# A change to a kernel

A Trainium2 kernel in raw Bass. Each change is traced through the code before it is run; then its result is given, and at the end why.

## The inputs

From the reference program:

~~~python
kernel_name = 'mk_adj_resnorm_d1_adj_r2_20b569'
_drawn_inputs = setup_inputs
def setup_inputs(seed: int=0):
    np.random.seed(seed)
    _w = jnp.asarray
    def _rec_inputs():
        import jax
        import jax.numpy as jnp
        _gk = jax.random.key(seed)
        x = 0.0002141 + 1 * jax.random.normal(jax.random.fold_in(_gk, 1), (8192, 128), jnp.float32)
        _a = jax.random.bernoulli(jax.random.fold_in(_gk, 2), 0.000976562, (8192, 8192))
        _a = jnp.logical_or(_a, jnp.swapaxes(_a, -1, -2))
        _a = jnp.logical_or(_a, jnp.eye(8192, dtype=bool))
        adj = _a.astype(jnp.int32)
        return (x, adj)
    x, adj = _rec_inputs()
    def _L0_gnn_setup():
        import jax, jax.numpy as jnp
        import numpy as np
        N, IN_DIM, OUT_DIM, K = (3072, 128, 32, 4)
        NEG_SLOPE = 0.2
        key = jax.random.key(seed)
        k1, k2, k3, k4 = jax.random.split(key, 4)
        h = jax.random.normal(k1, (N, IN_DIM), dtype=jnp.float32)
        adj = jax.random.randint(k2, (N, N), 0, 2, dtype=jnp.int32)
        W = jax.random.normal(k3, (OUT_DIM * K, IN_DIM), dtype=jnp.float32) * (1.414 / np.sqrt(IN_DIM))
        a = jax.random.normal(k4, (K, 2 * OUT_DIM), dtype=jnp.float32) * (1.414 / np.sqrt(OUT_DIM))
        return {'h': h, 'adj': adj, 'W': W, 'a': a}
    _L0_gnn_all = _L0_gnn_setup()
    _L0_gnn_in = {k: v for k, v in _L0_gnn_all.items() if k in ('W', 'a')}
    del _L0_gnn_all
    return {'x': x, 'adj': adj, 'L0_gnn_W': _L0_gnn_in['W'], 'L0_gnn_a': _L0_gnn_in['a']}
def setup_inputs(seed=0):
    import zlib
    import numpy as np
    out = dict(_drawn_inputs(seed))
    spreads = {}
    factors = {}
    for name, (base, spread) in spreads.items():
        noise = np.random.default_rng([zlib.crc32(name.encode()), seed]).standard_normal(out[name].shape)
        drawn = base * np.exp(spread * noise) if base else spread * noise
        out[name] = jnp.asarray(drawn.astype(out[name].dtype))
    for name, factor in factors.items():
        out[name] = (out[name] * factor).astype(out[name].dtype)
    return out
~~~

## The kernel

This version passes the check below. Lines that stand in the diff are not repeated here, as marked.

~~~python
from contextlib import ExitStack
import concourse.bass as bass
from concourse import mybir
def gat_layernorm(nc, x, adj, W, a, out):
    fp32, bf16, fp16, i32 = mybir.dt.float32, mybir.dt.bfloat16, mybir.dt.float16, mybir.dt.int32
    u8, i8, fp8 = mybir.dt.uint8, mybir.dt.int8, mybir.dt.float8e4
    ALU = mybir.AluOpType
    ACT = mybir.ActivationFunctionType
    AX = mybir.AxisListType
    P = 128
    N, D_IN = x.shape
    HEADS, D_OUT = a.shape[0], a.shape[1] // 2
    D_ALL = HEADS * D_OUT
    SLOPE, EPS = 0.2, 1e-5
    STEEP = 2.0 ** 40
    EXPONENT_BITS = 0x7F800000
    TINY = 1e-37
    ONES = 0x01010101
    U, E = 2, 2
    IB = U * E
    ROWS = IB * P
# ... lines 22 to 29 stand in the diff
    NS = 4
    NL = 2
    WORDS = ROWS * IB // 4
    HC = D_OUT + 1
    BP, FP = 3, 2
    BC, FC = BP * HC, FP * HC
    CH = BC + FC
    CHUNKS = IB * HEADS
    PER_BANK = 512 // CH
# ... lines 39 to 44 stand in the diff
    ctx = ExitStack()
    with ctx:
        def sb(name, shape, dt):
            return ctx.enter_context(nc.sbuf_tensor(name, shape, dt))
        def sem(name):
            return ctx.enter_context(nc.semaphore(name))
        G_words = sb("G", [P, JB, HEADS * BC], bf16)
        G = G_words[:, :, :].rearrange("p j (h s c) -> p j h s c", h=HEADS, s=BP)
        F = sb("F", [P, JB, HEADS, FP, HC], fp16)
        s_all = sb("s_all", [P, 2, HEADS, ROWS], fp32)
        adj_t = sb("adj_t", [P, NA, IB, ROWS], i32)
        edge = sb("edge", [P, N8, IB, ROWS], i8)
        step = sb("step", [P, NS, HEADS, WORDS], i32)
        rest = sb("rest", [P, NL, HEADS, WORDS], i32)
        xr = sb("xr", [P, 2, IB, D_IN], fp32)
        res, y = xr[:, 0], xr[:, 1]
        edge16 = edge[:, :, :, :].bitcast(bf16)
        step_u8, step_f8, rest_f8 = (
            t[:, :, :, :].bitcast(dt).rearrange("p n h (u i e) -> p n h u i e", u=U, e=E)
            for t, dt in ((step, u8), (step, fp8), (rest, fp8)))
        S_words = step[:, :, :, :].rearrange("p n h w -> p (n h w)").bitcast(fp32)
        w_sb, identf, proj = S_words[:, 0:D_IN], S_words[:, D_IN:D_IN + P], S_words[:, D_IN + P:D_IN + P + PC]
# ... lines 67 to 75 stand in the diff
        d_part = sb("d_part", [P, HEADS], fp32)
        d_max = sb("d_max", [P, HEADS], fp32)
        wh_part = sb("wh_part", [P, 2 * XT], fp32)
# ... lines 79 to 90 stand in the diff
        mv = sb("mv", [P, IB, 2], fp32)
        rstd = sb("rstd", [P, IB], fp32)
# ... lines 93 to 101 stand in the diff
        sT = nc.dram_tensor("sT_scratch", [HEADS, N], fp32, kind="Internal").ap()
        x_v = x.rearrange("(t u p e) f -> t p u e f", u=U, p=P, e=E)
# ... lines 104 to 132 stand in the diff
        act_compared = sem("act_compared")
        quad_past = sem("quad_past")
        pool_compared = sem("pool_compared")
        step_set = sem("step_set")
        rest_set = sem("rest_set")
        rest_done = sem("rest_done")
        acc_done = sem("acc_done")
        acc_act = sem("acc_act")
        res_loaded = sem("res_loaded")
        var_set = sem("var_set")
        rstd_set = sem("rstd_set")
        shift_set = sem("shift_set")
        y_set = sem("y_set")
        stored = sem("stored")
        dve_chain = sem("dve_chain")
        def chunks_of(b):
# ... lines 149 to 154 stand in the diff
        LEAD = 4
        SCALED = 14
        def done(n):
            return n + LEAD
# ... lines 159 to 194 stand in the diff
                sync.wait_ge(y_set, done(g + 1))
# ... lines 196 to 212 stand in the diff
            store_rows(GROUPS - 2)
            load_rows(GROUPS - 1)
            store_rows(GROUPS - 1)
# ... lines 216 to 226 stand in the diff
            nc.gpsimd.affine_select(out=identb[:, :], in_=identb[:, :], compare_op=ALU.not_equal, fill=1.0,
# ... lines 228 to 243 stand in the diff
                    pool.wait_ge(transposed, k - N8 + 1)
                nc.gpsimd.tensor_scalar(edge[:, k % N8], adj_t[:, k % NA], 1.0, -1.0, ALU.min, ALU.max).then_inc(edge_set, 1)
            def inverse_deviation(g):
                pool.wait_ge(var_set, done(g + 1))
# ... lines 248 to 256 stand in the diff
                for q in range(QUADS):
                    k = quad_no(g, q)
                    if k > 1:
                        pool.wait_ge(quad_past, k - 1)
                    if POOL_TILES:
                        if k >= NS:
                            pool.wait_ge(rest_done, k - NS + 1)
                        for n, h in POOL_TILES:
                            last = nc.gpsimd.tensor_scalar(step_u8[:, k % NS, h, n // E, :, n % E], s_all[:, g % 2, h],
                                                           STEEP, d_steep[:, q * IB + n, h:h + 1], ALU.mult, ALU.add)
                        last.then_inc(pool_compared, 1)
                    if k + N8 < GROUPS * QUADS:
                        take_edges(k + N8)
                    if q == 11 and g > 0:
                        inverse_deviation(g - 1)
            inverse_deviation(GROUPS - 1)
        @block.scalar
# ... lines 274 to 312 stand in the diff
                    n_ch = chunks_of(b)
                    act.wait_ge(acc_done, at(act, g * BANKS + b + 1))
                    nc.scalar.copy(late[:, b * USED:b * USED + n_ch * CH], acc[b][:, 0:n_ch * CH]).then_inc(acc_act, 1)
            def normalise(g):
                act.wait_ge(shift_set, g + 1)
                for b in range(IB):
                    last = nc.scalar.activation(y[:, b], y[:, b], ACT.Identity, scale=rstd[:, b:b + 1],
                                                bias=shift[:, b:b + 1])
                last.then_inc(y_set, 1)
            def group(g, n, first=False):
                act.wait_ge(s_loaded[n], 8 * (g + 2 - n))
                for q in range(QUADS):
                    if not first or q >= NS:
                        act.wait_ge(rest_done, at(act, quad_no(g, q) - NS + 1))
                    for b, h in ACT_TILES:
                        last = nc.scalar.activation(step_u8[:, q % NS, h, b // E, :, b % E], s_all[:, n, h], ACT.Sigmoid,
                                                    scale=STEEP, bias=d_steep[:, q * IB + b, h:h + 1])
                    last.then_inc(act_compared, 1)
                    if q == 1 and not first:
# ... lines 332 to 337 stand in the diff
                group(g, 1)
                group(g + 1, 0)
            group(GROUPS - 1, 1)
            take_sums(GROUPS - 1)
            normalise(GROUPS - 1)
        @block.vector
        def _(dve):
            links = [0]
            def link(ins):
# ... lines 347 to 418 stand in the diff
                    dve.wait_ge(s_loaded[n], 8 * (g + 2 - n))
                dve.wait_ge(transposed, nth)
                for b, h in DVE_TILES:
                    nc.vector.scalar_tensor_tensor(step_u8[:, q % NS, h, b // E, :, b % E], s_all[:, n, h],
                                                   d_neg[:, q * IB + b, h:h + 1], edgeT8[q % 2][:, b // E, :, b % E],
                                                   ALU.is_ge, ALU.logical_and)
                dve.wait_ge(act_compared, nth)
                dve.wait_ge(pool_compared, nth)
                nc.vector.scalar_tensor_tensor(step[:, q % NS, 0:HEADS - 1], edgeT[q % 2][:, 0:HEADS - 1], ONES,
                                               step[:, q % NS, 0:HEADS - 1], ALU.bitwise_and, ALU.bitwise_and)
                nc.vector.scalar_tensor_tensor(step[:, q % NS, HEADS - 1, 0:WORDS // U], edgeT[q % 2][:, HEADS - 1, 0:WORDS // U],
                                               ONES, step[:, q % NS, HEADS - 1, 0:WORDS // U], ALU.bitwise_and, ALU.bitwise_and
                                               ).then_inc(step_set, 1)
            def take_rest(g, q, waits=True):
                nth = at(dve, quad_no(g, q) + 1)
                dve.wait_ge(step_set, nth)
                if waits:
                    dve.wait_ge(rest_done, at(dve, quad_no(g, q) - NL + 1))
                nc.vector.scalar_tensor_tensor(rest[:, q % NL], step[:, q % NS], ONES, edgeT[q % 2],
                                               ALU.bitwise_xor, ALU.bitwise_and).then_inc(rest_set, 1)
            CHAIN0, CHAIN_STEP = links[0], 10
            def finish(g):
                got = [0]
                def then(ins):
                    got[0] += 1
                    ins.then_inc(dve_chain, 1)
                def wait_last():
                    dve.wait_ge(dve_chain, CHAIN0 + g * CHAIN_STEP + got[0])
                rows = bass.ds(g * IB, IB)
                def per_row(v, width):
                    return v.rearrange("p b h -> p (b h)").unsqueeze(2).to_broadcast([P, CHUNKS, width])
                top, low = acc_sb[:, :, 0:HC], acc_sb[:, :, BC:BC + HC]
                dve.wait_ge(acc_act, done((g + 2) * BANKS))
                nc.vector.tensor_tensor(low, low, acc_sb[:, :, BC + HC:CH], ALU.add)
                then(nc.vector.tensor_tensor(top, top, acc_sb[:, :, HC:2 * HC], ALU.add))
                yield
                wait_last()
                nc.vector.tensor_tensor(low, low, per_row(beta[:, rows, :], HC), ALU.mult)
                then(nc.vector.tensor_tensor(top, top, acc_sb[:, :, 2 * HC:BC], ALU.add))
                yield
                wait_last()
                then(nc.vector.tensor_tensor(top, top, per_row(alpha[:, rows, :], HC), ALU.mult))
                yield
                wait_last()
                then(nc.vector.tensor_tensor(top, top, low, ALU.add))
                yield
                wait_last()
                then(nc.vector.tensor_scalar(rden[:, :, :], top[:, :, D_OUT].rearrange("p (b h) -> p b h", h=HEADS),
                                             TINY, None, ALU.max))
                wait_last()
                then(nc.vector.reciprocal(rden[:, :, :], rden[:, :, :]))
                yield
                wait_last()
                dve.wait_ge(stored, 16 * done(g))
                then(nc.vector.tensor_tensor(y.rearrange("p b (h c) -> p (b h) c", h=HEADS), top[:, :, 0:D_OUT],
                                             per_row(rden[:, :, :], D_OUT), ALU.mult))
                yield
                wait_last()
                dve.wait_ge(res_loaded, 16 * g + 16)
                then(nc.vector.tensor_tensor(y, y, res, ALU.add))
                yield
                wait_last()
                for b in range(IB):
                    last = nc.vector.bn_stats(stats[:, b], y[:, b])
                then(last)
                wait_last()
                yield
                for b in range(IB):
                    last = nc.vector.bn_aggr(mv[:, b], stats[:, b])
                last.then_inc(dve_chain, 1)
                got[0] += 1
                wait_last()
                nc.vector.tensor_scalar(mv[:, :, 1], mv[:, :, 1], EPS, None, ALU.add).then_inc(var_set, 1)
                for _ in range(2):
                    yield
                assert got[0] == CHAIN_STEP
                dve.wait_ge(rstd_set, g + 1)
                nc.vector.scalar_tensor_tensor(shift[:, :], mv[:, :, 0], -1.0, rstd[:, :], ALU.mult, ALU.mult
                                               ).then_inc(shift_set, 1)
            def group(g, n, first=False, last=False):
                closing = iter(()) if first else finish(g - 1)
                for q in range(QUADS):
                    take_step(g, q, n)
                    take_rest(g, q, waits=not first or q >= NL)
                    if q > 0:
                        next(closing, None)
                    dve.sem_inc(quad_past, 1)
                for _ in closing:
                    pass
            group(0, 0, first=True)
            with dve.Fori(0, GROUPS // 2 - 1) as u:
                g = 2 * u + 1
                group(g, 1)
                group(g + 1, 0)
            group(GROUPS - 1, 1, last=True)
            for _ in finish(GROUPS - 1):
# ... lines 515 to 544 stand in the diff
                        last = nc.tensor.transpose(edgeT16[q % 2][:, u, b * P:(b + 1) * P],
                                                   edge16[:, q % N8, b, u * P:(u + 1) * P], identb[:, :])
                last.then_inc(transposed, 1)
            def add_quad(q, matrix, values, width, first, before=None, after=None):
                for k in range(BANKS):
                    if before is not None:
                        before(k)
                    for c in range(k * PER_BANK, k * PER_BANK + chunks_of(k)):
                        b, h = c // HEADS, c % HEADS
                        col = c % PER_BANK * CH + first
                        for n in range(IB):
                            last = nc.tensor.matmul(acc[k][:, col:col + width],
                                                    matrix[:, h, n // E, b * P:(b + 1) * P, n % E],
                                                    values[:, q * IB + n, h].rearrange("p s c -> p (s c)"),
                                                    start=False, stop=False, skip_group_check=True)
                    if after is not None:
                        after(k)
                return last
            def open_bank(g, k):
                pe.wait_ge(acc_act, done(g * BANKS + k + 1))
                nc.tensor.matmul(acc[k][:, USED:USED + 2], identb[:, :], zeros[:, :], start=True, stop=False,
                                 skip_group_check=True)
            def close_bank(k):
                nc.tensor.matmul(acc[k][:, USED:USED + 2], identb[:, :], zeros[:, :], start=False, stop=True,
                                 skip_group_check=True).then_inc(acc_done, 1)
            def group(g):
                for q in range(QUADS):
                    k = quad_no(g, q)
                    pe.wait_ge(step_set, k + 1)
# ... lines 574 to 589 stand in the diff
def kernel(**inputs):
    import numpy as np
    import concourse.bacc as bacc
    from concourse.bass_utils import run_bass_kernel_spmd
    nc = bacc.Bacc("TRN2", target_bir_lowering=False, num_devices=1)
    arrays, args = {}, []
    for name in _INS:
        v = np.ascontiguousarray(inputs[name])
        arrays[f"in_{name}"] = v
        args.append(nc.dram_tensor(f"in_{name}", v.shape, mybir.dt.from_np(v.dtype), kind="ExternalInput").ap())
    shape = inputs["x"].shape
    args.append(nc.dram_tensor("out", shape, mybir.dt.float32, kind="ExternalOutput").ap())
    gat_layernorm(nc, *args)
    r = run_bass_kernel_spmd(nc, [arrays], core_ids=[0])
    return r.results[0]["out"]
~~~

## The check

Each version is built for the chip and then run in the instruction-level simulator with its race detector on. The run must end, and the outputs must be finite and agree with the reference within bounds. A version can fail by a data race, a semaphore race, a deadlock, NaN or inf, wrong values, a read of memory that it has not written, or a refusal by the build. The simulator fills memory that was never written with NaN and refuses most reads of bytes that still belong to an earlier tile.

## Change 1, to the kernel above

~~~diff
--- before.py
+++ after.py
@@ -22,8 +22,6 @@
     GROUPS = N // ROWS
     QUADS = N // ROWS
     JB = N // P
-    TJ = 4
-    NW = 4
     XT = N // ROWS
     NA = 4
     N8 = 2
@@ -39,6 +37,10 @@
     BANKS = -(-CHUNKS // PER_BANK)
     USED = PER_BANK * CH
     PC = D_ALL + 2 * HEADS
+    TJ = 512 // (HEADS * HC)
+    UNITS = -(-JB // TJ)
+    NU = BANKS // 2
+    NX = 4
     DVE_TILES = [(3, 3), (2, 3)]
     POOL_TILES = [(3, 2), (2, 2), (1, 2), (3, 1), (2, 1)]
     ACT_TILES = [(n, h) for n in range(IB) for h in range(HEADS) if (n, h) not in DVE_TILES + POOL_TILES]
@@ -67,9 +69,11 @@
         a_blk = sb("a_blk", [P, 2 * HEADS], fp32)
         identb = sb("identb", [P, P], bf16)
         zeros = sb("zeros", [P, 2], bf16)
-        s_row = S_words[0:HEADS, D_IN + P + PC:D_IN + P + PC + 2 * ROWS].rearrange("p (n r) -> p n r", n=2)
-        sd = sb("sd", [P, JB, 2 * HEADS], fp32)
-        d_steep, d_neg = sd[:, :, 0:HEADS], sd[:, :, HEADS:2 * HEADS]
+        a_col = sb("a_col", [P, 2], fp32)
+        sd = sb("sd", [P, 2, JB, HEADS], fp32)
+        d_steep, d_neg = sd[:, 0], sd[:, 1]
+        x_sb = adj_t[:, :, :, :].rearrange("p n b r -> p (n b r)").bitcast(fp32).rearrange(
+            "p (t b f) -> p t b f", t=XT, b=IB)
         Bv, Fv = (s_all[:, 1, h, 0:JB * HEADS].rearrange("p (j h) -> p j h", h=HEADS) for h in range(2))
         alpha = sb("alpha", [P, JB, HEADS], fp32)
         beta = sb("beta", [P, JB, HEADS], fp32)
@@ -79,12 +83,10 @@
         wh_big = sb("wh_big", [P, 2], fp32)
         sigma = sb("sigma", [P, 2], fp32)
         late = sb("late", [P, CHUNKS * CH], fp32)
-        WIDE = TJ * HEADS * 2 * HC
-        in_S = D_IN + P + PC + 2 * ROWS
-        wide = [part.rearrange("p (t h k c) -> p t h k c", t=TJ, h=HEADS, k=2)
-                for start, words in ((0, late), (in_S, S_words))
-                for part in (words[:, start + n * WIDE:start + (n + 1) * WIDE] for n in range(NW // 2))]
-        xT = late[:, 0:2 * ROWS].rearrange("p (n r) -> p n r", n=2)
+        xT = late[:, 0:NX * ROWS].rearrange("p (n r) -> p n r", n=NX)
+        zs = late[:, 0:JB * HEADS].rearrange("p (j h) -> p j h", h=HEADS)
+        left = late[:, JB * HEADS:JB * HEADS + NU * TJ * HEADS * HC].rearrange("p (n j h c) -> p n j h c", n=NU, h=HEADS, c=HC)
+        s_rows = late[:, NX * ROWS:NX * ROWS + 2 * P].rearrange("p (n r) -> p n r", n=2)
         acc_sb = late[:, :].rearrange("p (k c) -> p k c", c=CH)
         rden = sb("rden", [P, IB, HEADS], fp32)
         stats = sb("stats", [P, IB, 6], fp32)
@@ -93,9 +95,11 @@
         eps_t = sb("eps_t", [P, 1], fp32)
         shift = sb("shift", [P, IB], fp32)
         half_t = sb("half_t", [P, IB], fp32)
-        Wh = G_words[:, :, :].bitcast(fp32)[:, :, 0:D_ALL]
+        Wh = G_words[:, :, :].bitcast(fp32)[:, :, 0:HEADS * HC].rearrange("p j (h c) -> p j h c", h=HEADS)
         bank = [ctx.enter_context(nc.psum_tensor(f"bank{n}", [P, 512], fp32)) for n in range(8)]
-        acc, tr, sp = bank[0:BANKS], bank[BANKS:8], bank[BANKS - 2:BANKS]
+        acc, tr = bank[0:BANKS], bank[BANKS:8]
+        wide_G, wide_F = ([acc[2 * n + k][:, 0:TJ * HEADS * HC].rearrange("p (j h c) -> p j h c", h=HEADS, c=HC)
+                           for n in range(NU)] for k in range(2))
         edgeT16 = [t[:, :].bitcast(bf16).rearrange("p (u i) -> p u i", u=U) for t in tr]
         edgeT8 = [t[:, :].bitcast(i8).rearrange("p (u i e) -> p u i e", u=U, e=E) for t in tr]
         edgeT = [t[:, :].bitcast(i32).unsqueeze(1).to_broadcast([P, HEADS, WORDS]) for t in tr]
@@ -104,29 +108,36 @@
         o_v = out.rearrange("(t u p e) f -> t p u e f", u=U, p=P, e=E)
         adj_v = adj.rearrange("(g u p e) (q n) -> g q p u e n", u=U, p=P, e=E, n=ROWS)
         sT_v = sT.rearrange("h (t n) -> t h n", n=ROWS)
+        sT_rows = sT.rearrange("h (n j p) -> n j h p", n=2, p=P)
         def blocks(t):
             return t.rearrange("p (u e) f -> p u e f", u=U)
         consts_set = sem("consts_set")
         w_loaded = sem("w_loaded")
-        x_loaded = [sem(f"x_loaded{n}") for n in range(2)]
+        a_set = sem("a_set")
+        x_loaded = [sem(f"x_loaded{n}") for n in range(XT)]
         xT_psum = sem("xT_psum")
         xT_copied = sem("xT_copied")
         wT_psum = sem("wT_psum")
         proj_set = sem("proj_set")
         wh_psum = sem("wh_psum")
         wh_copied = sem("wh_copied")
+        sd_copied = sem("sd_copied")
+        sT_psum = sem("sT_psum")
         s_copied = sem("s_copied")
         s_stored = sem("s_stored")
         s_loaded = [sem(f"s_loaded{n}") for n in range(2)]
         d_part_set = sem("d_part_set")
         d_max_set = sem("d_max_set")
         args_set = sem("args_set")
+        d_set = sem("d_set")
         exps_set = sem("exps_set")
         wide_set = sem("wide_set")
-        part_set = sem("part_set")
+        G0_set = sem("G0_set")
+        F0_set = sem("F0_set")
+        left_set = sem("left_set")
+        G1_set = sem("G1_set")
+        G2_set = sem("G2_set")
         f_set = sem("f_set")
-        rest1_set = sem("rest1_set")
-        rest2_set = sem("rest2_set")
         adj_loaded = [sem(f"adj_loaded{n}") for n in range(NA)]
         edge_set = sem("edge_set")
         transposed = sem("transposed")
@@ -149,6 +160,8 @@
             return min(PER_BANK, CHUNKS - b * PER_BANK)
         def quad_no(g, q):
             return g * QUADS + q
+        def unit(m):
+            return slice(m * TJ, min(m * TJ + TJ, JB))
         def at(eng, n):
             return n if isinstance(n, int) else eng.snap(n)
         block = ctx.enter_context(nc.Block())
@@ -159,36 +172,21 @@
         @block.sync
         def _(sync):
             sync.sem_inc(stored, 16 * LEAD)
-            sync.sem_inc(s_stored, 16 * LEAD)
             sync.dma_start(w_sb, W[:, :]).then_inc(w_loaded, 16)
-            sync.wait_ge(consts_set, 1)
-            for h in range(HEADS):
-                for side in range(2):
-                    sync.dma_start(a_blk[h * D_OUT:(h + 1) * D_OUT, side * HEADS + h:side * HEADS + h + 1],
-                                   a[h:h + 1, side * D_OUT:(side + 1) * D_OUT].rearrange("o n -> n o")
-                                   ).then_inc(w_loaded, 16)
-            def x_tile(t, n, waits):
-                if waits:
-                    sync.wait_ge(xT_psum, t - 1)
-                sync.dma_start(blocks(xr[:, n]), x_v[t]).then_inc(x_loaded[n], 16)
-            def s_store(t, n):
-                sync.wait_ge(s_copied, done(t + 1))
-                sync.dma_start(sT_v[t], s_row[:, n]).then_inc(s_stored, 16)
-            x_tile(0, 0, False)
-            x_tile(1, 1, False)
-            with sync.Fori(0, XT // 2 - 1) as u:
-                t = 2 * u
-                for n in range(2):
-                    x_tile(t + n + 2, n, True)
-                    s_store(t + n, n)
-            for n in range(2):
-                s_store(XT - 2 + n, n)
-            sync.wait_ge(s_stored, 16 * done(XT))
+            for side in range(2):
+                sync.dma_start(a_col[:, side:side + 1], a[:, side * D_OUT:(side + 1) * D_OUT].rearrange("h (c o) -> h c o", o=1)
+                               ).then_inc(w_loaded, 16)
+            for t in range(XT):
+                sync.dma_start(blocks(x_sb[:, t]), x_v[t]).then_inc(x_loaded[t], 16)
             def load_s(g, n):
                 src = sT_v[g].unsqueeze(0).to_broadcast([P, HEADS, ROWS])
                 sync.dma_start(s_all[:, n], src).then_inc(s_loaded[n], 16)
             def load_adj(g, q):
-                sync.wait_ge(edge_set, done(at(sync, quad_no(g, q) - NA + 1)))
+                k = quad_no(g, q)
+                if k < NA:
+                    sync.wait_ge(xT_psum, (k + 1) * XT // NA)
+                else:
+                    sync.wait_ge(edge_set, k - NA + 1)
                 for u in range(U):
                     sync.dma_start(adj_t[:, q % NA, u * E:(u + 1) * E], adj_v[g, q, :, u]).then_inc(adj_loaded[q % NA], 16)
             def store_rows(g):
@@ -196,17 +194,22 @@
                 sync.dma_start(o_v[g], blocks(y)).then_inc(stored, 16)
             def load_rows(g):
                 sync.dma_start(blocks(res), x_v[g]).then_inc(res_loaded, 16)
-            load_s(0, 0)
             for g in range(GROUPS):
                 for q in range(QUADS):
                     load_adj(g, q)
+                    if g == 0 and q + 1 == NA:
+                        for n in range(2):
+                            sync.wait_ge(s_copied, n + 1)
+                            sync.dma_start(sT_rows[n], s_rows[:, n]).then_inc(s_stored, 16)
+                        sync.wait_ge(s_stored, 32)
+                        load_s(0, 0)
                     if q == 4 and g > 0:
                         if g > 1:
                             store_rows(g - 2)
                         load_rows(g - 1)
                     if q == 6 and g + 1 < GROUPS:
                         if g == 0:
-                            sync.wait_ge(part_set, done(3 * (JB // TJ)))
+                            sync.wait_ge(wide_set, UNITS)
                         else:
                             sync.wait_ge(rest_done, quad_no(g, 0))
                         load_s(g + 1, (g + 1) % 2)
@@ -216,11 +219,11 @@
             sync.wait_ge(stored, 16 * done(GROUPS))
         @block.gpsimd
         def _(pool):
-            pool.sem_inc(edge_set, LEAD)
             nc.gpsimd.memset(a_blk[:, :], 0.0)
             nc.gpsimd.memset(zeros[:, :], 0.0)
             nc.gpsimd.memset(eps_t[:, :], EPS)
             nc.gpsimd.memset(half_t[:, :], -0.5)
+            nc.gpsimd.memset(Wh[:, :, :, D_OUT], 1.0)
             nc.gpsimd.memset(identb[:, :], 0.0)
             nc.gpsimd.memset(identf, 0.0).then_inc(consts_set, 1)
             pool.wait_ge(consts_set, 1)
@@ -228,16 +231,6 @@
                                     base=0, pattern=[[-1, P]], channel_multiplier=1).then_inc(consts_set, 1)
             nc.gpsimd.affine_select(out=identf, in_=identf, compare_op=ALU.not_equal, fill=1.0,
                                     base=0, pattern=[[-1, P]], channel_multiplier=1).then_inc(consts_set, 1)
-            pool.wait_ge(d_part_set, 1)
-            nc.gpsimd.partition_all_reduce(d_max[:, :], d_part[:, :], P, bass.bass_isa.ReduceOp.max).then_inc(d_max_set, 1)
-            pool.wait_ge(d_part_set, 2)
-            nc.gpsimd.partition_all_reduce(wh_big[:, 1:2], wh_big[:, 0:1], P, bass.bass_isa.ReduceOp.max).then_inc(d_max_set, 1)
-            with pool.Fori(0, JB // TJ // NW) as u:
-                m = NW * u
-                for n in range(NW):
-                    pool.wait_ge(part_set, done(3 * m + NW + n + 1))
-                    nc.gpsimd.tensor_tensor(wide[n][:, :, :, 0], wide[n][:, :, :, 0], G[:, bass.ds((m + n) * TJ, TJ), :, 1, :],
-                                            ALU.subtract).then_inc(rest2_set, 1)
             def take_edges(k):
                 pool.wait_ge(adj_loaded[k % NA], 16 * U * (k // NA + 1))
                 if k >= N8:
@@ -248,9 +241,16 @@
                 nc.gpsimd.tensor_tensor(rstd[:, :], mv[:, :, 1], half_t[:, :], ALU.pow).then_inc(rstd_set, 1)
             for k in range(N8):
                 take_edges(k)
-            if POOL_TILES:
-                pool.wait_ge(part_set, done(3 * (JB // TJ)))
-                pool.wait_ge(f_set, JB // TJ)
+            pool.wait_ge(d_part_set, 1)
+            nc.gpsimd.partition_all_reduce(d_max[:, :], d_part[:, :], P, bass.bass_isa.ReduceOp.max).then_inc(d_max_set, 1)
+            pool.wait_ge(d_part_set, 2)
+            nc.gpsimd.partition_all_reduce(wh_big[:, 1:2], wh_big[:, 0:1], P, bass.bass_isa.ReduceOp.max).then_inc(d_max_set, 1)
+            for m in range(UNITS):
+                pool.wait_ge(G1_set, m + 1)
+                blk = unit(m)
+                nc.gpsimd.tensor_tensor(G[:, blk, :, 2, :], left[:, m % NU, 0:blk.stop - blk.start], G[:, blk, :, 1, :],
+                                        ALU.subtract).then_inc(G2_set, 1)
+            pool.wait_ge(d_set, 1)
             for g in range(GROUPS):
                 if POOL_TILES:
                     pool.wait_ge(s_loaded[g % 2], 16 * (g // 2 + 1))
@@ -274,39 +274,52 @@
         def _(act):
             act.sem_inc(acc_act, BANKS + LEAD)
             act.sem_inc(y_set, LEAD)
-            for ready in (part_set, xT_copied, s_copied):
-                act.sem_inc(ready, LEAD)
-            act.wait_ge(wT_psum, 1)
-            nc.scalar.copy(proj, sp[0][:, 0:PC]).then_inc(proj_set, 1)
-            with act.Fori(0, XT // 2) as u:
-                t = 2 * u
-                for n in range(2):
-                    act.wait_ge(xT_psum, t + n + 1)
-                    if n == 0:
-                        act.wait_ge(wh_psum, done(t))
-                    nc.scalar.copy(xT[:, n], tr[n][:, :]).then_inc(xT_copied, 1)
-                for n in range(2):
-                    act.wait_ge(wh_psum, done(t + n + 1))
-                    act.wait_ge(s_stored, 16 * done(t))
-                    nc.scalar.copy(s_row[:, n], sp[n][0:HEADS, :]).then_inc(s_copied, 1)
+            act.wait_ge(consts_set, 1)
+            nc.scalar.activation(sigma[:, 0:1], eps_t[:, :], ACT.Exp)
+            def copy_x(t):
+                act.wait_ge(xT_psum, t + 1)
+                if t >= NX:
+                    act.wait_ge(wh_psum, t - NX + 1)
+                nc.scalar.copy(xT[:, t % NX], tr[t % 2][:, :]).then_inc(xT_copied, 1)
+            def copy_sd(t):
+                act.wait_ge(wh_psum, t + 1)
+                for half in range(2):
+                    src = acc[2 * (t % NU) + half][:, 0:2 * PC].rearrange("p (b c) -> p b c", b=2)
+                    last = nc.scalar.copy(sd[:, :, t * IB + 2 * half:t * IB + 2 * half + 2, :],
+                                          src[:, :, D_ALL:PC].rearrange("p b (s h) -> p s b h", s=2))
+                last.then_inc(sd_copied, 1)
+            for t in range(XT):
+                copy_x(t)
+                if t == 1:
+                    act.wait_ge(wT_psum, 1)
+                    nc.scalar.copy(proj, acc[BANKS - 1][:, 0:PC]).then_inc(proj_set, 1)
+                if t > 1:
+                    copy_sd(t - 2)
+            for t in range(XT - 2, XT):
+                copy_sd(t)
             act.wait_ge(args_set, 1)
-            nc.scalar.activation(Bv[:, :, :], Bv[:, :, :], ACT.Exp)
-            nc.scalar.activation(Fv[:, :, :], Fv[:, :, :], ACT.Exp, scale=SLOPE)
+            nc.scalar.activation(Fv[:, :, :], Bv[:, :, :], ACT.Exp, scale=SLOPE).then_inc(exps_set, 1)
+            act.wait_ge(exps_set, 1)
+            nc.scalar.activation(Bv[:, :, :], Bv[:, :, :], ACT.Exp).then_inc(exps_set, 1)
+            for n in range(2):
+                act.wait_ge(sT_psum, n + 1)
+                nc.scalar.copy(s_rows[:, n], tr[n][:, 0:P]).then_inc(s_copied, 1)
+            act.wait_ge(args_set, 2)
             nc.scalar.activation(alpha[:, :, :], alpha[:, :, :], ACT.Exp)
             nc.scalar.activation(beta[:, :, :], beta[:, :, :], ACT.Exp).then_inc(exps_set, 1)
-            with act.Fori(0, JB // TJ // NW) as u:
-                m = NW * u
-                for part, ready in ((0, wide_set), (1, rest1_set), (2, rest2_set)):
-                    for n in range(NW):
-                        act.wait_ge(ready, m + n + 1)
-                        blk = bass.ds((m + n) * TJ, TJ)
-                        last = nc.scalar.copy(G[:, blk, :, part, :], wide[n][:, :, :, 0])
-                        if part == 0:
-                            last = nc.scalar.activation(F[:, blk, :, 0, :], wide[n][:, :, :, 1], ACT.Copy,
-                                                        scale=sigma[:, 0:1])
-                        last.then_inc(part_set, 1)
-            act.wait_ge(part_set, done(3 * (JB // TJ)))
-            act.wait_ge(f_set, JB // TJ)
+            def second_part(m):
+                act.wait_ge(left_set, m + 1)
+                blk = unit(m)
+                nc.scalar.copy(G[:, blk, :, 1, :], left[:, m % NU, 0:blk.stop - blk.start]).then_inc(G1_set, 1)
+            for m in range(UNITS):
+                act.wait_ge(wide_set, m + 1)
+                blk = unit(m)
+                n = blk.stop - blk.start
+                nc.scalar.copy(G[:, blk, :, 0, :], wide_G[m % NU][:, 0:n]).then_inc(G0_set, 1)
+                nc.scalar.copy(F[:, blk, :, 0, :], wide_F[m % NU][:, 0:n]).then_inc(F0_set, 1)
+                if m > 0:
+                    second_part(m - 1)
+            second_part(UNITS - 1)
             def take_sums(g):
                 act.wait_ge(var_set, done(g))
                 for b in range(BANKS):
@@ -332,6 +345,7 @@
                         take_sums(g - 1)
                     if q == SCALED and not first:
                         normalise(g - 1)
+            act.wait_ge(d_set, 1)
             group(0, 0, first=True)
             with act.Fori(0, GROUPS // 2 - 1) as u:
                 g = 2 * u + 1
@@ -347,72 +361,78 @@
                 links[0] += 1
                 ins.then_inc(dve_chain, 1)
                 return links[0]
-            for ready in (wh_copied, var_set):
-                dve.sem_inc(ready, LEAD)
-            with dve.Fori(0, XT // 2) as u:
-                t = 2 * u
-                for n in range(2):
-                    dve.wait_ge(wh_psum, done(t + n + 1))
-                    for half in range(2):
-                        src = acc[2 * n + half][:, 0:2 * PC].rearrange("p (b c) -> p b c", b=2)
-                        blk = bass.ds((t + n) * IB + 2 * half, 2)
-                        nc.vector.tensor_copy(Wh[:, blk, :], src[:, :, 0:D_ALL])
-                        nc.vector.tensor_reduce(wh_part[:, bass.ds(2 * (t + n) + half, 1)], src[:, :, 0:D_ALL], AX.XY,
-                                                ALU.max, apply_absolute_value=True)
-                        nc.vector.tensor_copy(sd[:, blk, :], src[:, :, D_ALL:PC]).then_inc(wh_copied, 1)
-            dve.wait_ge(wh_copied, done(2 * XT))
-            s_c, d_c = sd[:, :, 0:HEADS], sd[:, :, HEADS:2 * HEADS]
+            dve.sem_inc(var_set, LEAD)
+            dve.wait_ge(consts_set, 1)
+            dve.wait_ge(w_loaded, 48)
+            for h in range(HEADS):
+                rows = slice(h * D_OUT, (h + 1) * D_OUT)
+                last = nc.vector.tensor_copy(a_blk[rows, :].rearrange("p (s h) -> p s h", s=2)[:, :, h], a_col[rows, :])
+            last.then_inc(a_set, 1)
+            for t in range(XT):
+                dve.wait_ge(wh_psum, t + 1)
+                for half in range(2):
+                    src = acc[2 * (t % NU) + half][:, 0:2 * PC].rearrange("p (b c) -> p b c", b=2)
+                    nc.vector.tensor_copy(Wh[:, t * IB + 2 * half:t * IB + 2 * half + 2, :, 0:D_OUT],
+                                          src[:, :, 0:D_ALL].rearrange("p b (h c) -> p b h c", h=HEADS))
+                    last = nc.vector.tensor_reduce(wh_part[:, 2 * t + half:2 * t + half + 1], src[:, :, 0:D_ALL], AX.XY,
+                                                   ALU.max, apply_absolute_value=True)
+                last.then_inc(wh_copied, 1)
+            dve.wait_ge(wh_copied, XT)
+            s_c, d_c = sd[:, 0], sd[:, 1]
+            dve.wait_ge(dve_chain, link(nc.vector.tensor_reduce(wh_big[:, 0:1], wh_part[:, :], AX.X, ALU.max)))
+            dve.wait_ge(sd_copied, XT)
             nc.vector.tensor_reduce(d_part[:, :], d_c.rearrange("p j h -> p h j"), AX.X, ALU.max).then_inc(d_part_set, 1)
-            dve.wait_ge(dve_chain, link(nc.vector.tensor_reduce(wh_big[:, 0:1], wh_part[:, :], AX.X, ALU.max)))
             nc.vector.tensor_scalar(wh_big[:, 0:1], wh_big[:, 0:1], 1.0, None, ALU.max).then_inc(d_part_set, 1)
             dve.wait_ge(d_max_set, 1)
             D_b = d_max[:, :].unsqueeze(1).to_broadcast([P, JB, HEADS])
-            nc.vector.tensor_tensor(Bv[:, :, :], d_c, D_b, ALU.subtract)
-            nc.vector.tensor_tensor(Fv[:, :, :], d_c, D_b, ALU.subtract)
+            nc.vector.tensor_tensor(Bv[:, :, :], d_c, D_b, ALU.subtract).then_inc(args_set, 1)
             dve.wait_ge(dve_chain, link(nc.vector.tensor_tensor(alpha[:, :, :], s_c, D_b, ALU.add)))
             dve.wait_ge(dve_chain, link(nc.vector.scalar_tensor_tensor(
                 beta[:, :, :], alpha[:, :, :], SLOPE, alpha[:, :, :], ALU.mult, ALU.max)))
-            zs = late[:, 0:JB * HEADS].rearrange("p (j h) -> p j h", h=HEADS)
             dve.wait_ge(dve_chain, link(nc.vector.tensor_tensor(zs, alpha[:, :, :], beta[:, :, :], ALU.subtract)))
-            dve.wait_ge(dve_chain, link(nc.vector.scalar_tensor_tensor(
-                beta[:, :, :], alpha[:, :, :], SLOPE, beta[:, :, :], ALU.mult, ALU.subtract)))
-            dve.wait_ge(dve_chain, link(nc.vector.tensor_scalar(d_steep, d_neg, STEEP, None, ALU.mult)))
-            nc.vector.tensor_scalar(d_neg, d_neg, -1.0, None, ALU.mult)
-            nc.vector.tensor_copy(alpha[:, :, :], zs).then_inc(args_set, 1)
+            nc.vector.scalar_tensor_tensor(beta[:, :, :], alpha[:, :, :], SLOPE, beta[:, :, :], ALU.mult, ALU.subtract)
             dve.wait_ge(d_max_set, 2)
             dve.wait_ge(dve_chain, link(nc.vector.tensor_scalar(
                 sigma[:, 0:1].bitcast(i32), wh_big[:, 1:2].bitcast(i32), EXPONENT_BITS, None, ALU.bitwise_and)))
+            nc.vector.tensor_copy(alpha[:, :, :], zs).then_inc(args_set, 1)
             dve.wait_ge(dve_chain, link(nc.vector.tensor_scalar(sigma[:, 1:2], sigma[:, 0:1], 2.0 ** -14, None, ALU.mult)))
             dve.wait_ge(dve_chain, link(nc.vector.reciprocal(sigma[:, 0:1], sigma[:, 1:2])))
             dve.wait_ge(exps_set, 1)
-            nc.vector.tensor_scalar(beta[:, :, :], beta[:, :, :], sigma[:, 1:2], None, ALU.mult)
-            def weigh(m, n):
-                blk = bass.ds((m + n) * TJ, TJ)
-                wh = Wh[:, blk, :].rearrange("p j (h c) -> p j h c", h=HEADS)
-                for k, v in enumerate((Bv, Fv)):
-                    vb = v[:, blk, :]
-                    nc.vector.tensor_copy(wide[n][:, :, :, k, D_OUT], vb)
-                    last = nc.vector.tensor_tensor(wide[n][:, :, :, k, 0:D_OUT], wh,
-                                                   vb.unsqueeze(3).to_broadcast([P, TJ, HEADS, D_OUT]), ALU.mult)
+            dve.wait_ge(dve_chain, link(nc.vector.tensor_scalar(Fv[:, :, :], Fv[:, :, :], sigma[:, 0:1], None, ALU.mult)))
+            dve.wait_ge(exps_set, 2)
+            def weigh(m):
+                blk = unit(m)
+                n = blk.stop - blk.start
+                for v, to, freed in ((Bv, wide_G, G0_set), (Fv, wide_F, F0_set)):
+                    if m >= NU:
+                        dve.wait_ge(freed, m - NU + 1)
+                        dve.wait_ge(left_set if freed is G0_set else f_set, m - NU + 1)
+                    last = nc.vector.tensor_tensor(to[m % NU][:, 0:n], Wh[:, blk],
+                                                   v[:, blk, :].unsqueeze(3).to_broadcast([P, n, HEADS, HC]), ALU.mult)
                 last.then_inc(wide_set, 1)
-            dve.wait_ge(args_set, 1)
-            with dve.Fori(0, JB // TJ // NW) as u:
-                m = NW * u
-                for n in range(NW):
-                    dve.wait_ge(part_set, done(3 * m - NW + n + 1))
-                    weigh(m, n)
-                for n in range(NW):
-                    dve.wait_ge(part_set, done(3 * m + n + 1))
-                    blk = bass.ds((m + n) * TJ, TJ)
-                    for t in range(TJ):
-                        last = nc.vector.scalar_tensor_tensor(
-                            F[:, (m + n) * TJ + t, :, 1, :], wide[n][:, t, :, 1], sigma[:, 0:1],
-                            F[:, (m + n) * TJ + t, :, 0, :], ALU.mult, ALU.subtract)
-                    last.then_inc(f_set, 1)
-                    nc.vector.tensor_tensor(wide[n][:, :, :, 0], wide[n][:, :, :, 0], G[:, blk, :, 0, :],
-                                            ALU.subtract).then_inc(rest1_set, 1)
-            dve.wait_ge(part_set, done(3 * (JB // TJ)))
-            dve.wait_ge(f_set, JB // TJ)
+            def leave(m):
+                blk = unit(m)
+                n = blk.stop - blk.start
+                dve.wait_ge(G0_set, m + 1)
+                if m >= NU:
+                    dve.wait_ge(G2_set, m - NU + 1)
+                nc.vector.tensor_tensor(left[:, m % NU, 0:n], wide_G[m % NU][:, 0:n], G[:, blk, :, 0, :],
+                                        ALU.subtract).then_inc(left_set, 1)
+                dve.wait_ge(F0_set, m + 1)
+                nc.vector.tensor_tensor(F[:, blk, :, 1, :], wide_F[m % NU][:, 0:n], F[:, blk, :, 0, :],
+                                        ALU.subtract).then_inc(f_set, 1)
+            for m in range(UNITS):
+                weigh(m)
+                if m > 0:
+                    leave(m - 1)
+                if m == 1:
+                    dve.wait_ge(sT_psum, 2)
+                    dve.wait_ge(dve_chain, link(nc.vector.tensor_scalar(d_steep, d_neg, STEEP, None, ALU.mult)))
+                    nc.vector.tensor_scalar(d_neg, d_neg, -1.0, None, ALU.mult).then_inc(d_set, 1)
+                if m == 2:
+                    dve.wait_ge(exps_set, 3)
+                    nc.vector.tensor_scalar(beta[:, :, :], beta[:, :, :], sigma[:, 1:2], None, ALU.mult)
+            leave(UNITS - 1)
             def take_step(g, q, n):
                 nth = at(dve, quad_no(g, q) + 1)
                 if q == 0:
@@ -515,30 +535,39 @@
                 pass
         @block.tensor
         def _(pe):
-            pe.sem_inc(wh_psum, LEAD)
             pe.wait_ge(consts_set, 3)
-            pe.wait_ge(w_loaded, 16 * (1 + 2 * HEADS))
-            nc.tensor.transpose(sp[0][:, 0:P], w_sb, identf)
-            nc.tensor.matmul(sp[0][:, P:PC], w_sb, a_blk[:, :], start=True, stop=True).then_inc(wT_psum, 1)
+            def transpose_x(t):
+                pe.wait_ge(x_loaded[t], 16)
+                if t > 1:
+                    pe.wait_ge(xT_copied, t - 1)
+                for b in range(IB):
+                    last = nc.tensor.transpose(tr[t % 2][:, b * P:(b + 1) * P], x_sb[:, t, b], identf)
+                last.then_inc(xT_psum, 1)
+            def project(t):
+                pe.wait_ge(xT_copied, t + 1)
+                if t >= NU:
+                    pe.wait_ge(wh_copied, t - NU + 1)
+                    pe.wait_ge(sd_copied, t - NU + 1)
+                for b in range(IB):
+                    last = nc.tensor.matmul(acc[2 * (t % NU) + b // 2][:, (b % 2) * PC:(b % 2 + 1) * PC],
+                                            xT[:, t % NX, b * P:(b + 1) * P], proj, start=True, stop=True)
+                last.then_inc(wh_psum, 1)
+            transpose_x(0)
+            transpose_x(1)
+            pe.wait_ge(a_set, 1)
+            pe.wait_ge(w_loaded, 48)
+            nc.tensor.transpose(acc[BANKS - 1][:, 0:P], w_sb, identf)
+            nc.tensor.matmul(acc[BANKS - 1][:, P:PC], w_sb, a_blk[:, :], start=True, stop=True).then_inc(wT_psum, 1)
             pe.wait_ge(proj_set, 1)
-            with pe.Fori(0, XT // 2) as u:
-                t = 2 * u
-                for n in range(2):
-                    pe.wait_ge(x_loaded[n], 8 * t + 16)
-                    pe.wait_ge(xT_copied, done(t))
-                    for b in range(IB):
-                        last = nc.tensor.transpose(tr[n][:, b * P:(b + 1) * P], xr[:, n, b], identf)
-                    last.then_inc(xT_psum, 1)
-                for n in range(2):
-                    pe.wait_ge(xT_copied, done(t + n + 1))
-                    if n == 0:
-                        pe.wait_ge(wh_copied, done(2 * t))
-                        pe.wait_ge(s_copied, done(t))
-                    for b in range(IB):
-                        nc.tensor.matmul(acc[2 * n + b // 2][:, (b % 2) * PC:(b % 2 + 1) * PC],
-                                         xT[:, n, b * P:(b + 1) * P], proj, start=True, stop=True)
-                    nc.tensor.matmul(sp[n][0:HEADS, :], proj[:, D_ALL:D_ALL + HEADS], xT[:, n],
-                                     start=True, stop=True).then_inc(wh_psum, 1)
+            for t in range(XT):
+                project(t)
+                if t + 2 < XT:
+                    transpose_x(t + 2)
+            pe.wait_ge(sd_copied, XT)
+            pe.wait_ge(xT_copied, XT)
+            for n in range(2):
+                nc.tensor.transpose(tr[n][:, 0:P], sd[:, 0, n * JB // 2:(n + 1) * JB // 2, :].rearrange("p j h -> p (j h)"), identf
+                                    ).then_inc(sT_psum, 1)
             def transpose_edges(q):
                 for u in range(U):
                     for b in range(IB):
@@ -574,16 +603,16 @@
                     add_quad(q, step_f8[:, q % NS], G, BC, 0, before=(lambda b: open_bank(g, b)) if q == 0 else None)
                     pe.wait_ge(rest_set, k + 1)
                     if k + 2 < GROUPS * QUADS:
-                        pe.wait_ge(edge_set, done(k + 3))
+                        pe.wait_ge(edge_set, k + 3)
                         transpose_edges(q + 2)
                     add_quad(q, rest_f8[:, q % NL], F, FC, BC, after=close_bank if q + 1 == QUADS else None
                              ).then_inc(rest_done, 1)
-            pe.wait_ge(s_copied, done(XT))
+            pe.wait_ge(s_copied, 2)
             for k in range(2):
-                pe.wait_ge(edge_set, done(k + 1))
+                pe.wait_ge(edge_set, k + 1)
                 transpose_edges(k)
-            pe.wait_ge(part_set, done(3 * (JB // TJ)))
-            pe.wait_ge(f_set, JB // TJ)
+            pe.wait_ge(G2_set, UNITS)
+            pe.wait_ge(f_set, UNITS)
             for g in range(GROUPS):
                 group(g)
 _INS = ["x", "adj", "L0_gnn_W", "L0_gnn_a"]
~~~

### Trace

1. Hunks in order.
   - TJ becomes 512//132 = 3, UNITS = 22, NU = 3, NX = 4.
   - a_col and a re-laid sd are added. x_sb lies over adj_t, and zs, left, xT and s_rows lie over late. Wh gains a ones column.
   - wide_G and wide_F move into acc banks. sT_rows is a new DRAM view.
   - Semaphores are replaced; most setup LEADs go.
   - Sync: x goes to 16 slots, a_col takes two DMAs, s takes two stores, and adj waits change.
   - Pool: memset of ones, reductions after two edge takes, third G part.
   - ACT, DVE and PE setup become unrolled loops.

2. Sizes. x_sb needs 16·4·128 = 8192 words, and adj_t has 4·4·512 = 8192. In late (2640 words), xT takes 0–2047, s_rows 2048–2303, zs 0–255 and left 256–1443. A Wh block is 132 fp32 of the 198 in a G block. wide uses 3·132 = 396 of 512 columns. Only a_col (8 bytes) is new SBUF, so space holds.

3. Weights. Sync issues W and two a_col loads, 48 in all. DVE waits `consts_set` 1 (a_blk zeroed) and `w_loaded` 48, copies [32,2] at partitions 0, 32, 64, 96, then raises `a_set`. PE waits `a_set` and 48. a_col's row h·32+c receives a[h, side·32+c], which matches the old block layout. Destination [128,1] against source [4,32,1] agrees in count and order. Does the builder accept unequal rank? No printed line decides it, and the Trainium skill does not say.

4. x pipeline. `transpose_x(2)` waits xT_copied 1, so tr[0] is drained. `copy_x(4)` waits wh_psum 1, so project(0) has read xT slot 0. project(2) writes acc[4] and acc[5]; acc[5] held the W transpose, closed by `proj_set`. project(3) reuses acc[0], acc[1] after wh_copied 1 and sd_copied 1. The last, project(15), waits for 13 of both, so project(12) is drained.
   Progress: ACT does copy 0, copy 1, proj, copy 2, sd 0. PE does project 0, transpose 2, project 1, transpose 3, project 2. project(3) needs sd 0, which needs only wh_psum 1. No cycle.

5. ACT and DVE in one bank. After wh_psum t+1, `copy_sd(t)` reads columns 128–135 and 264–271 of acc[2(t%3)+half], while DVE reads the same bank's Wh columns. Nothing orders the two. The Trainium skill's PSUM page says ScalarE-read against VectorE-read on one bank and quadrant collides on the chip. As a memory race there is no write between them. Whether the check counts simultaneous reads as a bank conflict is not settled by the code, so this stays an open risk.

6. adj_t reuse. load_adj(0,k) for k = 0..3 waits xT_psum 4, 8, 12, 16. Slot k holds tiles 4k..4k+3, exactly those already transposed. k = 4 waits edge_set 1. PE's waits `k + 1` and `k + 3` match the removed LEAD.

7. s path. sd[p,0,j,h] transposes to row j·4+h, column p, for 32 blocks per half. sT_rows[n][j,h,p] is sT[h,(32n+j)·128+p], the same order as the old t·512+b·128+p. PE waits sd_copied 16 and xT_copied 16 before reusing tr. ACT copies both and raises s_copied. Sync stores both and waits for the full 32 before load_s(0,0). PE waits s_copied 2 before edge transposes enter tr. Could sync block pool here? Pool needs only adj loads 0 and 1, issued earlier, before its reductions. It does not block.

8. Exponentials. Bv's argument is set, Fv = exp(0.2·Bv) raises exps 1, then Bv is exponentiated in place for exps 2. DVE scales Fv after exps 1 and a chain wait on sigma, then waits for 2. The scale is a power of two, so moving it ahead of the product changes no significant value, and beta·sigma[1] compensates after exps 3. ACT's priming write of sigma precedes the sd_copied increments that DVE waits on before its sigma write. eps_t is set before consts_set 1.

9. Splitting. weigh(0) writes acc[0], acc[1]; ACT copies G0 and F0; leave(0) waits for both and subtracts, with one PSUM input each. weigh(3) waits G0, left, F0 and f at 1, and leave(0) ran at m = 1. leave(3) reuses left slot 0 after G2_set 1, fed by second_part(0) at ACT's m = 1. Last unit: slice(63,64), one block. G0 overwrites Wh only in its own block, after wide_set, which follows both products. The ones column comes from the pool memset before consts_set 1. Pool reads left and G in SBUF only.

10. d_steep and step. d_steep overwrites s_c; DVE has waited sT_psum 2, which also ends identf's last reads inside step. ACT and pool wait d_set before writing step. DVE itself never waits d_set before reading d_neg: is that a same-engine hazard? weigh(3) follows d_neg, and leave(3) waits G0_set 4, which ACT raises only after wide_set 4. That closes it.

11. Handover. PE waits G2_set 22 and f_set 22; these follow every read of wide and left, so the acc banks are free, and take_sums may overwrite late. s_rows has been read by its DMA, since ACT waits s_loaded, which follows s_stored 32. load_s(1,1) overwrites Bv and Fv after wide_set 22. CHAIN0 is taken from links[0] after the added link in m == 1, so finish stays aligned.

12. No ordering, value or initialization fault was found. The riskiest new access is the shared-bank read in step 5; both sides are reads, and `wh_copied` with `sd_copied` closes them against the next PE write. The second is the DMA of unequal rank. The forecast is a pass, with a bank conflict as the main alternative.

Verdict before the run: it passes the check (chance of passing: 69 in 100).

### Result

The version failed with a data race.

~~~text
PsumBankConflict: PSUM bank conflict (core 0): Activation READ(bank0) and the earlier DVE READ(bank0) both use PSUM bank 0, partitions 0-31, and nothing orders them: the earlier instruction is DVE instruction #6 and engine Activation is only synchronized with DVE instructions through #4.
Prior Instruction I-4648 : DVE TensorReduce out=[dt.float32@wh_part_set:[[32, 128], [1, 1]]] in=[dt.float32@bank0_set:[[512, 128], [136, 2], [1, 128]]] op=AluOpType.max axis=AxisListType.XY apply_absolute_value=True 
Current Instruction I-3605 : ACT TensorCopy wait:S[wh_psum]>=1 out=[dt.float32@sd_set:[[512, 128], [256, 2], [1, 8]]] in=[dt.float32@bank0_set+128:[[512, 128], [4, 2], [136, 2], [1, 4]]] 
~~~

## Trying a fix

Step 5 found it: bank 0, partitions 0-31, is read by DVE `TensorReduce` #6 and by ACT's `copy_sd` after only `wh_psum` 1; ACT knows DVE only through #4. A repair that leaves ACT's copy in these banks must order both halves' reads; `wh_copied`, already raised after DVE's last one, can do so.

~~~diff
--- before.py
+++ after.py
@@ -284,4 +284,5 @@
             def copy_sd(t):
                 act.wait_ge(wh_psum, t + 1)
+                act.wait_ge(wh_copied, t + 1)
                 for half in range(2):
                     src = acc[2 * (t % NU) + half][:, 0:2 * PC].rearrange("p (b c) -> p b c", b=2)
~~~

`wh_copied` t + 1 follows DVE's copies and reductions in both banks of tile t. DVE's next use of those banks follows `project(t + 3)`, which waits for `sd_copied` t + 1, so both directions are ordered. DVE's loop waits only for `wh_psum`, so no cycle arises. The `wide_G` and `wide_F` accesses are already ordered by their own semaphores. No space is added; a later setup fault hidden by this early stop is the remaining risk. Chance of passing: 84 in 100.

The patched version passed the check.

The run confirms that waiting for `wh_copied` in `copy_sd` cures the bank conflict and that nothing behind it fails the check; the patched version was not run on a chip. ACT's copy stays, but gives up its overlap with DVE's reads of the same tile. One forecast sentence is false for the last three tiles: no `project(t + 3)` exists, and `dve.wait_ge(sd_copied, XT)` holds DVE back from those banks before `weigh`.

## Why change 1 failed

The deciding rule is in the Trainium skill's PSUM page: ScalarE and VectorE may not use one bank and 32-partition quadrant at once, reads against reads and disjoint columns included. Before the change ACT read `sp` and `tr`, banks 4 to 7, while DVE read banks 0 to 3.

That page measured the read pair raising the error on 20 of 20 executes, mostly with wrong data. A chip would be exposed too; this kernel was not run on one.

The trace in hindsight. Step 5 found the pair and stated that "Nothing orders the two", then left it as "an open risk" because whether the check counts simultaneous reads as a bank conflict "is not settled by the code". The PSUM page cited in the same step counts reads by ACT and DVE, and the result files the bank conflict as a data race.

Step 12 then said that no ordering fault was found, which contradicts step 5. Its closure is true but beside the point: `wh_copied` and `sd_copied` order each reader before the next PE write, and in the failing version say nothing about ACT against DVE within a tile. It also ranked a conflict present from tile 0 below a pass.

The printed code was enough: `copy_sd` waits on `wh_psum` only, and so does the DVE loop. The removed `sp` lines showed that ACT had used separate banks.

The DMA of unequal rank, left open in step 3, stands in the patched version and was accepted.

To carry over. When a change moves a PSUM read to another bank or engine, list every engine that uses that bank and quadrant and may run at the same time, whichever semaphores they wait on. Two accesses by ScalarE and VectorE to one bank and quadrant need an ordering between them, even when both are reads and their columns are disjoint.
